# A change to a kernel

A Trainium2 kernel in raw Bass. Each change is traced through the code before it is run; then its result is given, and at the end why.

## The inputs

From the reference program:

~~~python
kernel_name = 'mk_adaln_ffn_d4_seqx_r8_f31e35'
~~~

The reference program's inputs, by name, type and shape:

~~~text
x: float32 [128, 32, 128]
cond_1024: float32 [128, 128]
L0_cond_W_router: float32 [8, 256]
L0_cond_router_bias: float32 [8]
L0_cond_s_w1: float32 [2, 256, 128]
L0_cond_s_w3: float32 [2, 256, 128]
L0_cond_s_w2: float32 [2, 128, 256]
L0_cond_r_w1: float32 [8, 128, 128]
L0_cond_r_w2: float32 [8, 128, 128]
L0_ffn_gate_w: float32 [128, 8]
L0_ffn_w1: float32 [8, 128, 512]
L0_ffn_w2: float32 [8, 512, 128]
L1_cond_Wx: float32 [128, 512]
L1_cond_Wh: float32 [128, 512]
L1_cond_b: float32 [512]
L1_ffn_w1: float32 [512, 128]
L1_ffn_conv_w: float32 [512, 1, 3]
L1_ffn_conv_b: float32 [512]
L1_ffn_w2: float32 [128, 512]
L2_cond_Wx: float32 [128, 128]
L2_cond_Wh: float32 [128, 128]
L2_cond_b: float32 [128]
L2_ffn_W1: float32 [512, 128]
L2_ffn_b1: float32 [512]
L2_ffn_W2: float32 [128, 512]
L2_ffn_b2: float32 [128]
L3_cond_W: float32 [128, 256]
L3_cond_b: float32 [128]
L3_cond_alpha: float32 [128]
L3_ffn_W_r: float32 [128, 128]
L3_ffn_W_k: float32 [128, 128]
L3_ffn_W_v: float32 [128, 128]
L3_ffn_mu_r: float32 [128]
L3_ffn_mu_k: float32 [128]
~~~

## The kernel

This version passes the check below. Parts that the changes do not touch are left out, as marked.

~~~python
from contextlib import ExitStack
import concourse.bass as bass
from concourse import mybir
F32 = mybir.dt.float32
BF16 = mybir.dt.bfloat16
F32R = mybir.dt.float32r
U32 = mybir.dt.uint32
ALU = mybir.AluOpType
ACT = mybir.ActivationFunctionType
X = mybir.AxisListType.X
N, T, C = 128, 32, 128
P = 128
TOK = N * T
NTILE = TOK // P
SEQ_TILE = P // T
E = 8
BANK = 512
HS_TILES = 4
CHUNK = 512
NCHUNK = TOK // CHUNK
TILES_CHUNK = CHUNK // P
CAP = 2 * T // E
H0 = 512
HT = H0 // P
SLOT_TILE = SEQ_TILE * E * CAP
SLOT_E = SEQ_TILE * CAP
GROUPS = 4
TILES_GROUP = NTILE // GROUPS
SLOT_GE = TILES_GROUP * SLOT_E
# ... lines 30 to 32 left out
def ds(start, size):
    return bass.ds(start, size)
def build_program(nc, t, out):
# ... lines 36 to 38 left out
    def sem(name):
        return ctx.enter_context(nc.semaphore(name))
    with ctx:
        pe, act, dve, pool, sp = nc.tensor, nc.scalar, nc.vector, nc.gpsimd, nc.sync
        bank = [ctx.enter_context(nc.psum_tensor(f"bank{i}", [P, BANK], F32)) for i in range(8)]
        xT = sb("xT", [P, TOK])
# ... lines 45 to 48 left out
        ident = sb("ident", [P, P])
# ... lines 50 to 69 left out
        with ExitStack() as layer0:
# ... lines 71 to 220 left out
            th = [sb0(f"th{k}", [P, CHUNK]) for k in range(2)]
            pb = [sb0(f"pb{k}", [P, CHUNK]) for k in range(2)]
            gl = [in_x1(f"gl{k}", k * CHUNK, CHUNK) for k in range(2)]
            hidden = [sb0(f"hidden{k}", [P, CHUNK]) for k in range(3)]
# ... lines 225 to 239 left out
            ctok_low0 = sb0("ctok_low0", [P, CHUNK], F32R)
# ... lines 241 to 246 left out
            hidden_hl = [[sbb(f"hidden{u}_{k}", [P, CHUNK], F32R) for k in ("high", "low")] for u in range(3)]
            x_hl = [[sbb(f"x{par}_{k}", [P, CHUNK], F32R) for k in ("high", "low")] for par in range(2)]
            s_split, s_whi, s_xs = sem("s_split"), sem("s_whi"), sem("s_xs")
            def split(hl, src, done, count):
                high, low = hl
                dve.tensor_copy(high[:, :], src).then_inc(done, 1)
                dve.wait_ge(done, count)
                return dve.tensor_tensor(low[:, :], src, high[:, :].bitcast(F32), ALU.subtract).then_inc(done, 1)
# ... lines 255 to 264 stand in the diff
                pe.matmul(dst, wh[:, cols], vl[:, :], start=False, stop=False)
                return pe.matmul(dst, wl[:, cols], vh[:, :], start=False, stop=stop)
            s_ab, s_th, s_p, s_q = sem("s_ab"), sem("s_th"), sem("s_p"), sem("s_q")
            s_r, s_gelu, s_gg = sem("s_r"), sem("s_gelu"), sem("s_gg")
            s_hi, s_lo, s_down = sem("s_hi"), sem("s_lo"), sem("s_down")
            s_gr, s_acc, s_tr, s_ct, s_sc, s_sce = ([sem("s_gr0"), sem("s_gr1")], sem("s_acc"), sem("s_tr"), sem("s_ct"),
                                                    sem("s_sc"), sem("s_sce"))
            NSH, NRO = HS_TILES, E
            UNITS = [u for j in range(NSH) for u in (("sh", j), ("ro", 2 * j), ("ro", 2 * j + 1))]
            NUNITS, LEAD_B = len(UNITS), 3
            ab_bank, r_bank, acc_bank = [(bank[0], bank[1]), (bank[2], bank[3])], bank[4:6], bank[6:8]
            def first_products(c, par, unit, last=False):
                kind, j = unit
                cols = slice(j * P, (j + 1) * P)
                if unit == UNITS[0]:
                    pe.wait_ge(s_xs, 2 * c + 2)
                if kind == "sh":
                    k = c * NSH + j
                    for b, w in zip(ab_bank[j % 2], (sw1_hl, sw3_hl)):
                        if b is ab_bank[j % 2][0] and not (below(c, 1) and j < 2):
                            pe.wait_ge(s_q, k - 1)
                        product(b[:, :], w, cols, x_hl[par], True, True).then_inc(s_ab, 1)
                else:
                    k = c * NRO + j
                    if not (below(c, 1) and j < 2):
                        pe.wait_ge(s_gelu if below(c, 1) else s_gg, k - 1)
                    product(r_bank[j % 2][:, :], rw1_hl, cols, x_hl[par], True, True).then_inc(s_r, 1)
            def hidden_free(c, u):
                if not (below(c, 1) and u < 3):
                    dve.wait_ge(s_lo, c * NUNITS + (u - 2))
            def hidden_high(c, u, unit):
                kind, j = unit
                if kind == "sh":
                    act.wait_ge(s_q, c * NSH + j + 1)
                else:
                    act.wait_ge(s_gg, c * NRO + j + 1)
# ... lines 301 to 311 stand in the diff
                                   ALU.subtract).then_inc(s_lo, 1)
            def second_product(c, par, u, unit):
                kind, j = unit
                if u == 0 and not (below(c, 2)):
                    pe.wait_ge(s_sce, c - 1)
                pe.wait_ge(s_lo, c * NUNITS + (u + 1))
                product(acc_bank[par][:, :], sw2_hl if kind == "sh" else rw2_hl, slice(j * P, (j + 1) * P),
                        hidden_hl[u % 3], u == 0, u == NUNITS - 1).then_inc(s_down, 1)
            def chunk_transposes(c, par):
                pe.wait_ge(s_acc, c + 1)
                for i in range(TILES_CHUNK):
                    mm = pe.transpose(acc_bank[par][:, i * P:(i + 1) * P], cst[:, i * P:(i + 1) * P], ident[:, :])
                mm.then_inc(s_tr, 1)
            def chunk_scores(c, par, last=False):
                if not last:
                    pe.wait_ge(s_ct, c + 1)
                dst = bank[5] if last else acc_bank[par]
                for i in range(TILES_CHUNK):
                    mm = pe.matmul(dst[:, i * E:(i + 1) * E], cst[:, i * P:(i + 1) * P], gate_w[:, :],
                                   start=True, stop=True)
                mm.then_inc(s_sc, 1)
            def chunk_evacuate(c, par):
                act.wait_ge(s_down, (c + 1) * NUNITS)
                if not (below(c, 1)):
                    act.wait_ge(s_sc, c)
                act.copy(cst[:, :], acc_bank[par][:, :]).then_inc(s_acc, 1)
            def chunk_store_tokens(c, par):
                dve.wait_ge(s_tr, c + 1)
                dve.tensor_copy(ctok[:, ds(c * TILES_CHUNK, TILES_CHUNK), :].rearrange("p i k -> p (i k)"),
                                acc_bank[par][:, :]).then_inc(s_ct, 1)
            def chunk_store_scores(c, par, last=False):
                src = bank[5] if last else acc_bank[par]
# ... lines 344 to 346 left out
            def load_gate_rows(c, par):
                sp.wait_ge(s_gg, (c - 1) * NRO)
# ... lines 349 to 353 left out
            def shared_on_vector(c, u, j):
# ... lines 355 to 361 left out
                dve.tensor_tensor(hidden[u % 3][:, :], pb[j % 2][:, :], ab_bank[j % 2][1][:, :], ALU.mult).then_inc(s_q, 1)
            def routed_gelu(c, j):
                act.wait_ge(s_r, c * NRO + j + 1)
                act.activation(r_bank[j % 2][:, :], r_bank[j % 2][:, :], ACT.Gelu).then_inc(s_gelu, 1)
            def routed_gated(c, par, j, u):
                dve.wait_ge(s_gelu, c * NRO + j + 1)
                dve.tensor_tensor(hidden[u % 3][:, :].rearrange("p (i k) -> p i k", k=P),
                                  r_bank[j % 2][:, :].rearrange("p (i k) -> p i k", k=P),
                                  gate_rows[par][:, :, j, :], ALU.mult).then_inc(s_gg, 1)
            CHOICE_CHUNK, LAST_GATHER = 5, (8, 9, 10, 11)
            def chunk(c, par, last=False):
                n = len(UNITS)
                units = UNITS
                for u in range(n):
# ... lines 376 to 379 left out
                    if c == CHOICE_CHUNK + 1 and u == 0:
# ... lines 381 to 383 left out
                    elif not last:
# ... lines 385 to 391 left out
                    if c == CHOICE_CHUNK and u == 7:
# ... lines 393 to 396 left out
                    if last and u in LAST_GATHER:
                        if u == LAST_GATHER[0]:
                            pe.wait_ge(s_q, NCHUNK * NSH)
                        gather_product(LAST_GATHER.index(u))
                for u, (kind, j) in enumerate(units):
                    if kind == "sh":
                        k = c * NSH + j
# ... lines 404 to 414 stand in the diff
                    if u == 3 and not last:
                        x_high(c + 1, 1 - par)
# ... lines 417 to 422 stand in the diff
                if last:
                    hidden_high(c, n - 1, units[n - 1])
                    for q in range(3):
                        gather_copy(q, (0,), act, s_gx)
                for u in range(n):
                    hidden_low(c, u)
                    if u == 6 and not last:
                        x_low(c + 1, 1 - par)
# ... lines 431 to 446 stand in the diff
                        chunk_store_scores(0, 0)
                    if u == (10 if last else 9):
                        chunk_store_scores(c - 1, 1 - par)
                    if c == CHOICE_CHUNK - 1 and u == 10:
                        choice_scores(0)
                    if c == CHOICE_CHUNK and u == 3:
                        choice_probs(0)
                    if last and u in (1, 2):
# ... lines 455 to 462 stand in the diff
                        choice_tables(0, None, (3,))
# ... lines 464 to 473 stand in the diff
                    load_gate_rows(c + 1, 1 - par)
                if c == 2:
                    sp.wait_ge(s_gtc, 3)
                    sp.dma_start(g_dram[192:256, :], gatesT[0:64, 0, :]).then_inc(s_ga, 16)
                    sp.wait_ge(s_ga, 48)
                if c == CHOICE_CHUNK:
                    choice_store(0)
                if c == CHOICE_CHUNK + 1:
# ... lines 482 to 486 left out
            def load_expert(c):
                sp.dma_start(w1[:, ds(c, 1), :], t["f_w1"][:, ds(c, 1), :]).then_inc(s_wffn, 16)
                sp.dma_start(w2[:, ds(c, 1), :, :], t["f_w2"][:, ds(c, 1), :, :]).then_inc(s_wffn, 16)
            s_sel, s_l2, s_l2m, s_lg, s_exp = sem("s_sel"), sem("s_l2"), sem("s_l2m"), sem("s_lg"), sem("s_exp")
            s_da, s_gb, s_gt, s_gtc, s_ga = sem("s_da"), sem("s_gb"), sem("s_gt"), sem("s_gtc"), sem("s_ga")
# ... lines 492 to 497 left out
            V_RO0, V_RO1 = 2 * NSH, 2 * NSH + NRO
            PART0, PART1, PART2 = (0, 8, 4, 5, 31), (8, 24, 4, 5, 78), (24, 32, 3, 2, 109)
            first_r = bank[0:2]
            s_warm = sem("s_warm")
            def split_moe(k):
                hl, w = MOE[k]
                act.wait_ge(s_wmoe[k], 16)
                if hl is sw2_hl:
                    act.mul(w[:, :], w[:, :], 1.0 / 16.0).then_inc(s_sw2, 1)
                    act.wait_ge(s_sw2, 1)
                act.copy(hl[0][:, :], w[:, :]).then_inc(s_whi, 1)
            def split_moe_low(k, half=None):
# ... lines 510 to 513 left out
                ins = pool.tensor_tensor(hl[1][:, cols], w[:, cols], hl[0][:, cols].bitcast(F32), ALU.subtract)
                ins.then_inc(s_split, 1)
            def logits(lo, hi):
                for i in range(lo, hi):
                    mm = pe.matmul(ps_logit[:, i * E:(i + 1) * E], xT[:, i * P:(i + 1) * P], wr_x[:, :],
                                   start=False, stop=True, skip_group_check=True)
                return mm
            def gate_columns(j):
                if j >= 2:
                    pe.wait_ge(s_gg, j - 1)
                for i in range(TILES_CHUNK):
                    mm = pe.transpose(bank[2 + j % 2][:, i * P:(i + 1) * P], gates[:, i, j:j + 1].to_broadcast([P, P]),
                                      ident[:, :])
                mm.then_inc(s_gb, 1)
# ... lines 528 to 532 left out
            def first_shared():
                for k, (b, (wh, wl)) in enumerate(zip(ab_bank[0], (sw1_hl, sw3_hl))):
                    pe.wait_ge(s_whi, k + 1)
                    pe.matmul(b[:, :], wh[:, 0:P], x_hl[0][0][:, :], start=True, stop=False)
                    if k == 0:
                        pe.wait_ge(s_xs, 2)
                    pe.matmul(b[:, :], wh[:, 0:P], x_hl[0][1][:, :], start=False, stop=False)
            def first_shared_low():
                for k, (b, (wh, wl)) in enumerate(zip(ab_bank[0], (sw1_hl, sw3_hl))):
                    pe.wait_ge(s_split, k + 1)
                    pe.matmul(b[:, :], wl[:, 0:P], x_hl[0][0][:, :], start=False, stop=True).then_inc(s_ab, 1)
# ... lines 544 to 706 left out
            def part_views(part):
                lo, hi, b, _, _ = part
# ... lines 709 to 715 left out
            def route_bias(part):
                lo, hi = part[0:2]
# ... lines 718 to 741 left out
            def route_chosen(part):
                lo, hi = part[0:2]
# ... lines 744 to 747 left out
            def route_share(part):
                lo, hi = part[0:2]
# ... lines 750 to 756 left out
            def route_gates(part):
                lo, hi = part[0:2]
# ... lines 759 to 781 left out
            def first_chunks_dve():
# ... lines 783 to 831 left out
                for j in range(NRO):
# ... lines 833 to 835 left out
                    routed_gated(1, 1, j, V_RO1 + j)
                    if j == 0:
                        dve.wait_ge(s_gg, NRO)
# ... lines 839 to 853 left out
            def first_low(v):
                pool.wait_ge(s_hi, v + 1)
                pool.tensor_tensor(hidden_hl[v % 3][1][:, :], hidden[v % 3][:, :], hidden_hl[v % 3][0][:, :].bitcast(F32),
                                   ALU.subtract).then_inc(s_lo, 1)
            def first_chunks_pool():
# ... lines 859 to 864 left out
                x_low(1, 1)
                first_low(2)
                first_low(3)
                for v in range(4, 2 * NUNITS):
# ... lines 869 to 876 stand in the diff
                sp.wait_ge(s_gtc, 1)
                sp.dma_start(g_dram[32:64, :], gatesT[0:32, 0, :]).then_inc(s_ga, 16)
                sp.wait_ge(s_ga, 16)
# ... lines 880 to 885 left out
            s_dc, s_ac, s_pc, s_vc = sem("s_dc"), sem("s_ac"), sem("s_pc"), sem("s_vc")
            s_sr, s_srt, s_slots = sem("s_sr"), sem("s_srt"), sem("s_slots")
# ... lines 888 to 890 left out
            def dve_c(ins):
                step_c[0] += 1
                ins.then_inc(s_dc, 1)
# ... lines 894 to 896 left out
            def choice_scores(h):
# ... lines 898 to 900 left out
                dve_c(dve.tensor_tensor(sc, sc, mx.to_broadcast([P, HALF, E]), ALU.subtract))
# ... lines 902 to 911 left out
            def choice_transpose(h, dst):
                pe.wait_ge(s_dc, h * TABLES + PROBS)
                pe.transpose(dst[:, 0:P], tiles_of(sel, h).rearrange("p i e -> p (i e)"), ident[:, :]).then_inc(s_pc, 1)
            def choice_tables(h, src, sequences=range(SEQ_TILE)):
# ... lines 916 to 918 left out
                for b in sequences:
                    seq = probT[:, h, b * T:(b + 1) * T]
# ... lines 921 to 938 left out
            def slots_transpose(h, dst):
                pe.wait_ge(s_sr, 32 * (h + 1))
                for k in range(2):
                    mm = pe.transpose(dst[:, k * NTILE:(k + 1) * NTILE], slot_rows[h][k][:, :], ident[0:NTILE, 0:NTILE])
                mm.then_inc(s_srt, 1)
# ... lines 944 to 948 left out
            HALF_TILES = 4
            h_bank, y_bank, m_bank = bank[0:4], bank[4:6], bank[6:8]
            LEAD = 3
# ... lines 952 to 957 stand in the diff
            ctok_hl0 = [(in_x1("ctok0_high", 0, 512, F32R)[:, :], in_x1("ctok0_low", 512, 512, F32R)[:, :]),
                        (in_x1("ctok1_high", 1536, 512, F32R)[:, :], ctok_low0[:, :])]
            xin_parts = [[nc.alloc_sbuf_tensor_at(f"xin{half}_{part_name}", [P, E * SLOT_GE], F32R,
                                                  offset=at_big + 4 * (2 * half + k) * E * SLOT_GE)[:, :]
                          for k, part_name in enumerate(("high", "low"))] for half in range(2)]
# ... lines 963 to 983 left out
            def tokens_high(eng, g, par):
                k = 2 * g + par
                if g >= 2:
                    eng.wait_ge(s_ga2, 2 * k - 2)
                eng.wait_ge(s_cs, 2 * k)
                cast = eng.copy if eng is act else eng.tensor_copy
                cast(tokens(g, par)[0], half_tokens(g, par)).then_inc(s_cs, 1)
            def tokens_low(g, par):
                k = 2 * g + par
                high, low = tokens(g, par)
                dve.wait_ge(s_cs, 2 * k + 1)
                if g >= 2:
                    dve.wait_ge(s_ga2, 2 * k - 2)
                dve.tensor_tensor(low, half_tokens(g, par), high.bitcast(F32), ALU.subtract).then_inc(s_cs, 1)
            def gather_banks(q):
                return m_bank if q >= 4 else bank[2:4] if q % 2 else bank[0:2]
            def gather_product(q):
# ... lines 1001 to 1004 left out
                if free > 0:
                    pe.wait_ge(s_gx, free)
                    pe.wait_ge(s_gxl, min(free, 4))
                for i in range(2):
                    tile = 2 * b + i
                    slots = slice(tile * SLOT_TILE, (tile + 1) * SLOT_TILE)
                    for half, dst in zip(tokens(g, par), gather_banks(q)):
                        mm = pe.matmul(dst[:, i * SLOT_TILE:(i + 1) * SLOT_TILE], half[:, tile * C:(tile + 1) * C],
                                       chosen(g, par)[:, slots], start=True, stop=True)
                mm.then_inc(s_ga2, 1)
            def gather_copy(q, parts, eng, done):
                g, par, b = q // 4, (q // 2) % 2, q % 2
                eng.wait_ge(s_ga2, q + 1)
                at = (par * HALF_TILES + 2 * b) * SLOT_E
                cast = eng.copy if eng is act else eng.tensor_copy
                for k in parts:
                    dst = xin(g, k).rearrange("p (e s) -> p e s", e=E)[:, :, at:at + 2 * SLOT_E]
                    cp = cast(dst.rearrange("p e (i s) -> p e i s", i=2),
                              gather_banks(q)[k][:, :].rearrange("p (i e s) -> p e i s", i=2, e=E))
                cp.then_inc(done, 1)
            def expert_split(k):
                e = k % E
                if k >= 2:
                    dve.wait_ge(s_h, 2 * k - 2)
                high, low = w1_hl[e % 2]
                dve.tensor_copy(high[:, :], w1[:, e, :]).then_inc(s_es, 1)
                dve.wait_ge(s_es, 2 * k + 1)
                dve.tensor_tensor(low[:, :], w1[:, e, :], high[:, :].bitcast(F32), ALU.subtract).then_inc(s_es, 1)
            def expert_up(w):
# ... lines 1034 to 1043 left out
                for i in range(2):
                    ht = 2 * b + i
                    mm = product(h_bank[w % 4][:, i * SLOT_GE:(i + 1) * SLOT_GE], w1_hl[e % 2],
                                 slice(ht * P, (ht + 1) * P), x_parts, True, True)
                mm.then_inc(s_h, 1)
            def expert_down(w):
                e, b = (w % U2) // 2, w % 2
                pe.wait_ge(s_hg, w + 1)
                if b == 0 and w >= 4:
                    pe.wait_ge(s_ye, w // 2 - 1)
                for i in range(2):
                    ht = 2 * b + i
                    mm = pe.matmul(y_bank[e % 2][:, 0:SLOT_GE], w2[:, e, ht, :], hb[w % 4][:, i * SLOT_GE:(i + 1) * SLOT_GE],
                                   start=(ht == 0), stop=(ht == HT - 1))
                mm.then_inc(s_y2, 1)
# ... lines 1059 to 1077 left out
            yT = sb0("yT", [P, TILES_GROUP, E, SLOT_E])
            ysl = sb0("ysl", [P, 2 * TILES_GROUP, P])
            scat = sb0("scat", [P, 2 * TILES_GROUP, P])
            yflat = yT[:, :, :, :].rearrange("p i e k -> p (i e k)")
            slot_flat = slot_cols[:, :, :].rearrange("p a b -> p (a b)")
            GATHER_AFTER = {5: 0, 7: 1, 9: 2, 11: 3}
            def slots_turn(g, h):
                for b in range(2):
                    n = 4 * g + 2 * h + b
                    if h == 0 and b == 0:
                        pe.wait_ge(s_ye, g * E + E // 2)
                        if g == 0:
                            pe.wait_ge(s_sum, MEANS)
                        if g == 1:
                            pe.wait_ge(s_slots, 2)
                        if g < GROUPS - 1:
                            pe.wait_ge(s_gx, 4 * (g + 2))
                        elif g:
                            pe.wait_ge(s_res, 2 * g)
                    elif h == 1:
                        pe.wait_ge(s_ye, (g + 1) * E)
                        pe.wait_ge(s_yl, n - 1)
                    for i in range(4):
                        block = 2 * (4 * b + i) + h
                        mm = pe.transpose(m_bank[b][:, i * P:(i + 1) * P], yflat[:, block * P:(block + 1) * P], ident[:, :])
                    mm.then_inc(s_yt, 1)
            def slots_out(g, h):
                for b in range(2):
                    act.wait_ge(s_yt, 4 * g + 2 * h + b + 1)
                    if g and h == 0 and b == 0:
                        act.wait_ge(s_so, 2 * g)
                    dst = ysl[:, 8 * b:8 * b + 8, :].rearrange("p (i h) k -> p i h k", h=2)[:, :, h, :]
                    act.copy(dst, m_bank[b][:, :].rearrange("p (i k) -> p i k", k=P)).then_inc(s_yl, 1)
            def scatter(g, b):
                pe.wait_ge(s_yl, 4 * g + 3 + b)
                pe.wait_ge(s_st, 2 * g + b + 1)
                for i in range(4):
                    tile = 4 * b + i
                    for h in range(2):
# ... lines 1117 to 1124 stand in the diff
                                  m_bank[b][:, :].rearrange("p (n t) -> p n t", t=T)[:, :, t0:t1], ALU.add
                                  ).then_inc(s_res, 1)
            def scatter_tables(g, blocks):
                for k in blocks:
                    if k == 0 and g:
                        dve.wait_ge(s_so, 2 * g)
                    col = g * (2 * TILES_GROUP) + k
                    ins = dve.tensor_scalar(scat[:, k, :], iota_tok[:, :], slot_flat[:, col:col + 1],
                                            slot_flat[:, col + 2 * NTILE:col + 2 * NTILE + 1], ALU.is_equal, ALU.mult)
                    if k % E == E - 1:
                        ins.then_inc(s_st, 1)
            def output_copy(g, e):
                dve.wait_ge(s_y2, g * U2 + 2 * e + 2)
                if g and e == 0:
                    dve.wait_ge(s_yt, 4 * g - 2)
                if g and e == E // 2:
                    dve.wait_ge(s_yt, 4 * g)
                dve.tensor_copy(yT[:, :, e, :], y_bank[e % 2][:, 0:SLOT_GE].rearrange("p (i k) -> p i k", k=SLOT_E)
                                ).then_inc(s_ye, 1)
            def group_sp(g):
                if g == 0:
                    sp.wait_ge(s_down, NCHUNK * NUNITS)
                if g < GROUPS - 1:
# ... lines 1148 to 1154 left out
            def group_pe(g):
                for u in range(U2):
                    w = g * U2 + u
                    if w + LEAD < GROUPS * U2:
# ... lines 1159 to 1161 left out
                    if g == 0 and u == 4:
                        pe.wait_ge(s_ye, 1)
                        choice_transpose(1, y_bank[0][:, SLOT_GE:SLOT_GE + P])
# ... lines 1165 to 1167 left out
                    if g and u == 0:
                        slots_turn(g - 1, 1)
                    if g and u == 2:
                        scatter(g - 1, 0)
                        scatter(g - 1, 1)
                    if g == 0 and u == 1:
                        slots_transpose(0, m_bank[0])
                    if g < GROUPS - 1 and u in GATHER_AFTER:
# ... lines 1176 to 1179 left out
                        if g and q % 4 == 0:
                            pe.wait_ge(s_res, 2 * g)
                        gather_product(q)
                    if g == 0 and u == 12:
                        pe.wait_ge(s_gx, 8)
                        weight_total(m_bank[1][:, 0:4])
# ... lines 1186 to 1193 stand in the diff
                    act.wait_ge(s_h, w + 1)
                    if w >= 4:
                        act.wait_ge(s_y2, w - 3)
                    act.activation(hb[w % 4][:, :], h_bank[w % 4][:, :], ACT.Gelu).then_inc(s_hg, 1)
                    if g == 0 and u == 1:
                        choice_exp(1)
                    if g < GROUPS - 1 and u in (2, 6):
# ... lines 1201 to 1217 stand in the diff
                        if e in (1, 3):
# ... lines 1219 to 1229 stand in the diff
                    if g == 0 and e == 2:
                        choice_tables(1, y_bank[0][:, SLOT_GE:SLOT_GE + P], (0, 1))
                    if g == 0 and e == 3:
                        choice_tables(1, None, (2, 3))
# ... lines 1234 to 1236 left out
                    if g == 0 and e == 6:
                        weight_means(m_bank[1][:, 0:4])
                    if g == 1 and e == 6:
                        slots_copy(1, m_bank[0])
            for eng in (pe, dve):
                eng.wait_ge(s_down, NCHUNK * NUNITS)
# ... lines 1243 to 1245 left out
            for g in range(GROUPS):
                group_sp(g)
                group_pe(g)
                group_act(g)
                group_dve(g)
                if g == 0:
                    prepare_weights()
# ... lines 1253 to 1264 stand in the diff
                residual(GROUPS - 1, b, FIRST_STEPS, T)
        with ExitStack() as layers:
            def sb1(name, shape, dt=F32):
                return layers.enter_context(nc.sbuf_tensor(name, shape, dt))
            NPAIR = T // 2
            gates_t, tc = sb1("gates_t", [P, 5, N]), sb1("tc", [P, N])
            products, hL = sb1("products", [P, 2, N]), sb1("hL", [P, 2, N])
            mx1, m1, sc1 = sb1("mx1", [P, T]), sb1("m1", [P, T]), sb1("sc1", [P, T])
            mx2, m2, sc2, m2w = sb1("mx2", [P, T]), sb1("m2", [P, T]), sb1("sc2", [P, T]), sb1("m2w", [P, T])
# ... lines 1274 to 1281 left out
            h3 = sb1("h3", [P, T + 1, N])
# ... lines 1283 to 1292 left out
            c_init = sem("c_init")
            c_gh, c_tg, c_products, c_cell, c_tc, c_hL = (sem(f"c_{n}") for n in (
                "gh", "tg", "products", "cell", "tc", "hL"))
            c_hn, c_mx1, c_m1, c_sc1, c_v1, c_qT, c_q1T = (sem(f"c_{n}") for n in (
                "hn", "mx1", "m1", "sc1", "v1", "qT", "q1T"))
            c_taps, c_conv, c_th, c_hs, c_mx2, c_m2, c_sc2 = (sem(f"c_{n}") for n in (
                "taps", "conv", "th", "hs", "mx2", "m2", "sc2"))
            c_v2, c_q2, c_q2n, c_q2T, c_y, c_ys, c_yT, c_x2 = (sem(f"c_{n}") for n in (
                "v2", "q2", "q2n", "q2T", "y", "ys", "yT", "x2"))
            c_rnn, c_h2, c_h2hi, c_h2lo, c_down, c_x3 = (sem(f"c_{n}") for n in (
                "rnn", "h2", "h2hi", "h2lo", "down", "x3"))
            c_up, c_g2 = [sem("c_up0"), sem("c_up1")], [sem("c_g20"), sem("c_g21")]
            c_leak, c_g3, c_p3, c_pre3, c_h3, c_diff, c_xr, c_xk = (sem(f"c_{n}") for n in (
                "leak", "g3", "p3", "pre3", "h3", "diff", "xr", "xk"))
            c_rk, c_tr, c_kr, c_kk, c_v, c_o1, c_out, s_out = (sem(f"c_{n}") for n in (
# ... lines 1308 to 1320 left out
            def last(v):
# ... lines 1322 to 1328 left out
            def bank_up(v, half):
                return bank[3] if v < PAIRS or (v == PAIRS and half == 0) else bank[(0, 1, 2)[2 * (v - PAIRS) + half - 1]]
# ... lines 1331 to 1336 left out
            def dve_init():
                dve.wait_ge(s_h, U2 * GROUPS)
                dve.wait_ge(s_es, 2 * GROUPS * E)
# ... lines 1340 to 1342 left out
            def act_init():
                act.wait_ge(s_h, U2 * GROUPS)
                act.copy(h2[:, 3, :], condT[:, :]).then_inc(c_init, 1)
                act.copy(ident_bf[:, :], ident[:, :]).then_inc(c_init, 1)
            def pool_init():
                pool.wait_ge(s_h, U2 * GROUPS)
                pool.memset(xr[:, 0, 0:1], 0.0).then_inc(c_init, 1)
                pool.memset(xk[:, 0, 0:1], 0.0).then_inc(c_init, 1)
            def gate_bias(t):
                if has(t):
                    if t:
                        pe.wait_ge(c_tg, t)
                    pe.matmul(ps_gates[:, :], lstm_bias[:, :], sel_lstm[:, :], start=True, stop=False,
# ... lines 1356 to 1361 stand in the diff
                        pe.matmul(ps_gates[:, q * N:(q + 1) * N], lstm_wx[:, q * P:(q + 1) * P], x1[:, t, :],
                                  start=False, stop=False, skip_group_check=True)
            def gate_h(t):
                if has(t):
                    if t:
                        pe.wait_ge(c_hL, t)
                    for q in range(4):
# ... lines 1369 to 1374 stand in the diff
                    if t >= 2:
                        pe.wait_ge(c_q1T, t // 2)
                    pe.transpose(ps_hn[:, t % 2, :], hL[:, t % 2, :], ident[:, :]).then_inc(c_hn, 1)
            def turn_q1(t):
                if has(t):
                    pe.wait_ge(c_v1, 2 * (t // 2) + 2)
                    pe.transpose(ps_qT[:, t % 2, :], v1[:, t % 2, :], ident[:, :]).then_inc(c_qT, 1)
            def up_tap(t, j):
                k = 3 * t + j
                if has(t) and 1 <= k < 3 * T - 1:
# ... lines 1385 to 1390 left out
            def turn_q2(t):
                if has(t):
# ... lines 1393 to 1397 left out
                    for f in range(HT):
                        mm = pe.transpose(ps_q2T[:, f * P:(f + 1) * P], q2[:, (t // 2) % 2, t % 2, f * P:(f + 1) * P],
                                          ident_bf[:, :])
                    mm.then_inc(c_q2n, 1)
            def down1(t):
                if has(t):
# ... lines 1404 to 1406 left out
                    for f in range(HT):
                        mm = pe.matmul(ps_y, q2T[:, t % 2, f, :], ffn1_w2[:, f, :], start=(f == 0), stop=(f == HT - 1))
                    mm.then_inc(c_y, 1)
            def turn_y(t):
                if has(t):
                    pe.wait_ge(c_ys, t + 1)
                    pe.transpose(ps_yT, ys[:, t % 2, :], ident[:, :]).then_inc(c_yT, 1)
# ... lines 1414 to 1420 left out
            def up2(v, half):
                if has_block(v):
# ... lines 1423 to 1428 left out
                    else:
                        pe.wait_ge(c_h2, last(v) + 1)
                        if v == PAIRS and half == 0:
                            pe.wait_ge(c_x3, v)
                        elif v == PAIRS:
                            pe.wait_ge(c_tg, T)
                        else:
                            pe.wait_ge(c_conv, 3 * T - 2)
                    for i in range(2):
                        f = 2 * half + i
                        w, dst = ffn2_w1[:, f * P:(f + 1) * P], bank_up(v, half)[:, i * width(v) * N:(i + 1) * width(v) * N]
                        if v < PAIRS:
                            pe.matmul(dst, w, h2_high[:, :, :].rearrange("p s n -> p (s n)"), start=True, stop=False)
                            mm = pe.matmul(dst, w, h2_low[:, :, :].rearrange("p s n -> p (s n)"), start=False, stop=True)
                        else:
                            mm = pe.matmul(dst, w.bitcast(F32), h2[:, last(v) % 4, :], start=True, stop=True)
                    mm.then_inc(c_up[half], 1)
            def down2(v):
                if has_block(v):
                    pe.wait_ge(c_g2[0], v + 1)
                    pe.wait_ge(c_g2[1], v + 1)
                    for f in range(HT):
                        mm = pe.matmul(bank_down(v), ffn2_w2[:, f, :], part(g2[:, f, :, :], v),
# ... lines 1452 to 1635 left out
            def quantise_hs(p):
                if has_pair(p):
# ... lines 1638 to 1640 left out
                    dve.tensor_scalar(q2[:, p % 2, :, :], v2[:, :, :], MAGIC, 127.0, ALU.subtract, ALU.min).then_inc(c_q2, 1)
# ... lines 1642 to 1659 left out
            def shift_diff(v):
                if has_block(v):
                    dve.wait_ge(c_h3, last(v) + 1)
# ... lines 1663 to 1665 left out
                    dve.tensor_tensor(part(diff, v), steps(h3, v, 1), steps(h3, v), ALU.subtract).then_inc(c_diff, 1)
            def mix(v, dst, mu, done):
                if has_block(v):
# ... lines 1669 to 1671 left out
                    dve.scalar_tensor_tensor(part(dst, v), part(diff, v), mu[:, 0:1], steps(h3, v),
                                             ALU.mult, ALU.add).then_inc(done, 1)
# ... lines 1674 to 1684 left out
            def split_h2(p):
                if has_pair(p):
                    src = h2[:, 2 * (p % 2):2 * (p % 2) + 2, :]
                    pool.wait_ge(c_h2, 2 * p + 2)
                    if p:
                        pool.wait_ge(c_up[1], p)
                    pool.tensor_copy(h2_high[:, :, :], src).then_inc(c_h2hi, 1)
                    pool.wait_ge(c_h2hi, p + 1)
# ... lines 1693 to 1699 stand in the diff
            TURNS = 17
            def pe_program():
                ready(pe)
                for q in range(TURNS):
# ... lines 1704 to 1953 left out
                tanh_r(16)
                square_k(16)
            def dve_program():
# ... lines 1957 to 1967 stand in the diff
                    inverse_h(q - 3)
                    gate_products(2 * (q - 2))
                    result(q - 11)
                    new_cell(2 * (q - 2))
                    conv_next(2 * (q - 4) + 1)
# ... lines 1973 to 1978 stand in the diff
                    max_hs(q - 5)
                    conv_last(2 * (q - 4) + 1)
                    step_hs(q - 5)
                    gate_products(2 * (q - 2) + 1)
                    inverse_hs(q - 5)
                    new_cell(2 * (q - 2) + 1)
                    conv_next(2 * (q - 3))
# ... lines 1986 to 1991 stand in the diff
                    max_h(q - 2)
                    quantise_hs(q - 5)
                    gated3(2 * (q - 8) + 1)
# ... lines 1995 to 2194 left out
~~~

## The check

Each version is built for the chip and then run in the instruction-level simulator with its race detector on. The run must end, and the outputs must be finite and agree with the reference within bounds. A version can fail by a data race, a semaphore race, a deadlock, NaN or inf, wrong values, a read of memory that it has not written, or a refusal by the build. The simulator fills memory that was never written with NaN and refuses most reads of bytes that still belong to an earlier tile.

## Change 1, to the kernel above

~~~diff
--- before.py
+++ after.py
@@ -255,10 +255,13 @@
             def x_high(c, par):
                 act.wait_ge(s_r, (c - 1) * NRO)
                 act.copy(x_hl[par][0][:, :], xT[:, ds(c * CHUNK, CHUNK)]).then_inc(s_xs, 1)
-            def x_low(c, par):
+            def x_low(c, par, half=None):
                 pool.wait_ge(s_xs, 2 * c + 1)
-                pool.tensor_tensor(x_hl[par][1][:, :], xT[:, ds(c * CHUNK, CHUNK)], x_hl[par][0][:, :].bitcast(F32),
-                                   ALU.subtract).then_inc(s_xs, 1)
+                a, n = (0, CHUNK) if half is None else (half * CHUNK // 2, CHUNK // 2)
+                ins = pool.tensor_tensor(x_hl[par][1][:, a:a + n], xT[:, ds(c * CHUNK + a, n)],
+                                         x_hl[par][0][:, a:a + n].bitcast(F32), ALU.subtract)
+                if half != 0:
+                    ins.then_inc(s_xs, 1)
             def product(dst, w_hl, cols, v_hl, start, stop):
                 (wh, wl), (vh, vl) = w_hl, v_hl
                 pe.matmul(dst, wh[:, cols], vh[:, :], start=start, stop=False)
@@ -301,11 +304,14 @@
                 if not (below(c, 1) and u < 3):
                     act.wait_ge(s_down, c * NUNITS + (u - 2))
                 act.copy(hidden_hl[u % 3][0][:, :], hidden[u % 3][:, :]).then_inc(s_hi, 1)
-            def hidden_high_beside(c):
-                dve.wait_ge(s_q, c * NSH + 1)
-                dve.wait_ge(s_hi, c * NUNITS)
-                dve.wait_ge(s_down, c * NUNITS - 2)
-                dve.tensor_copy(hidden_hl[0][0][:, :], hidden[0][:, :]).then_inc(s_hi, 1)
+            def hidden_high_beside(c, u):
+                if u == 0:
+                    dve.wait_ge(s_q, c * NSH + 1)
+                else:
+                    dve.wait_ge(s_gg, c * NRO + 1)
+                dve.wait_ge(s_hi, c * NUNITS + u)
+                dve.wait_ge(s_down, c * NUNITS + u - 2)
+                dve.tensor_copy(hidden_hl[u][0][:, :], hidden[u][:, :]).then_inc(s_hi, 1)
             def hidden_low(c, u):
                 pool.wait_ge(s_hi, c * NUNITS + (u + 1))
                 pool.tensor_tensor(hidden_hl[u % 3][1][:, :], hidden[u % 3][:, :], hidden_hl[u % 3][0][:, :].bitcast(F32),
@@ -404,11 +410,11 @@
                         act.wait_ge(s_ab, 2 * k + 1)
                         act.wait_ge(s_p, k - 1)
                         act.activation(th[j % 2][:, :], ab_bank[j % 2][0][:, :], ACT.Tanh, scale=0.5).then_inc(s_th, 1)
-                    else:
+                    elif not (c == CHOICE_CHUNK and u == 1):
                         routed_gelu(c, j)
                     if u == 0:
                         hidden_high(c - 1, n - 1, UNITS[n - 1])
-                    elif not (c == CHOICE_CHUNK and u == 1 or last and u == n - 1):
+                    elif not (c == CHOICE_CHUNK and u in (1, 2) or last and u == n - 1):
                         hidden_high(c, u - 1, units[u - 1])
                     if u == 2:
                         chunk_evacuate(c - 1, 1 - par)
@@ -417,6 +423,7 @@
                     if c == 3 and u == 0:
                         store_turned(acc_bank[par][0:64, 0:P], 2)
                     if c == CHOICE_CHUNK and u == 0:
+                        routed_gelu(c, 0)
                         choice_exp(0)
                     if last and u == n - 2:
                         hidden_high(c, n - 2, units[n - 2])
@@ -431,16 +438,15 @@
                 for u, (kind, j) in enumerate(units):
                     if kind == "sh":
                         shared_on_vector(c, u, j)
-                        if c == CHOICE_CHUNK and u == 0:
-                            hidden_high_beside(c)
                     else:
                         if j == 0:
                             dve.wait_ge(s_gr[par], 16 * (c // 2) if par == 0 else 16 * ((c // 2) + 1))
                         hidden_free(c, u)
                         routed_gated(c, par, j, u)
+                    if c == CHOICE_CHUNK and u < 2:
+                        hidden_high_beside(c, u)
                     if last and u == 6:
                         tokens_high(dve, 0, 1)
-                        tokens_low(0, 1)
                     if u == 6:
                         chunk_store_tokens(c - 1, 1 - par)
                     if c == 2 and u == 0:
@@ -455,8 +461,8 @@
                         gather_onehot(0, u - 1)
                     if last and u == 3:
                         tokens_high(dve, 0, 0)
-                    if last and u == 5:
-                        tokens_low(0, 0)
+                    if last and u in (5, 8):
+                        tokens_low(0, u // 8)
                     if c == CHOICE_CHUNK and u >= 9:
                         choice_tables(0, acc_bank[1 - par][:, P:2 * P], (u - 9,))
                     if c == CHOICE_CHUNK + 1 and u == 1:
@@ -464,10 +470,11 @@
                     if c == CHOICE_CHUNK + 1 and u == 4:
                         choice_rows(0)
                 if last:
-                    gather_copy(0, (1,), dve, s_gxl)
+                    for q in range(2):
+                        gather_copy(q, (1,), dve, s_gxl)
                     dve.wait_ge(s_wffn, 32 * E)
                     expert_split(0)
-                    for q in range(1, 4):
+                    for q in range(2, 4):
                         gather_copy(q, (1,), dve, s_gxl)
                     expert_split(1)
                 if not last:
@@ -869,8 +876,8 @@
                     first_low(v)
                     if v in (7, 9):
                         split_moe_low(4, v // 9)
-                    if v == V_RO1 - 3:
-                        x_low(2, 0)
+                    if v in (V_RO1 - 3, V_RO1 + 2):
+                        x_low(2, 0, v // V_RO1)
             def first_chunks_sp():
                 load_expert(0)
                 load_expert(1)
@@ -952,6 +959,7 @@
             U2 = 2 * E
             s_ld, s_oh, s_cs, s_ga2, s_gx = [sem("s_ld0"), sem("s_ld1")], sem("s_oh"), sem("s_cs"), sem("s_ga2"), sem("s_gx")
             s_res, s_es, s_gxl = sem("s_res"), sem("s_es"), sem("s_gxl")
+            s_yl1, s_ye1, s_rest = sem("s_yl1"), sem("s_ye1"), sem("s_rest")
             s_h, s_hg, s_y2, s_y, s_ye, s_yt, s_yl, s_st, s_so = (sem(n) for n in (
                 "s_h", "s_hg", "s_y2", "s_y", "s_ye", "s_yt", "s_yl", "s_st", "s_so"))
             onehot0 = [in_x1(f"onehot0{par}", 2048 + par * 1024, 1024, F32R)[:, :] for par in range(2)]
@@ -1117,8 +1125,51 @@
                         mm = pe.matmul(m_bank[b][:, i * P:(i + 1) * P], ysl[:, 2 * tile + h, :], scat[:, 2 * tile + h, :],
                                        start=(h == 0), stop=(h == 1))
                 mm.then_inc(s_so, 1)
+            def scatter_early(b):
+                g = GROUPS - 1
+                pe.wait_ge(s_yl, 4 * g + b + 1)
+                pe.wait_ge(s_st, 2 * g + b + 1)
+                for i in range(4):
+                    tile = 4 * b + i
+                    pe.matmul(m_bank[b][:, i * P:(i + 1) * P], ysl[:, 2 * tile, :], scat[:, 2 * tile, :],
+                              start=(i == 0), stop=False, skip_group_check=True)
+            def scatter_late(b, t0, t1, done):
+                if t0 == 0:
+                    pe.wait_ge(s_yl if b == 0 else s_yl1, 4 * GROUPS - 1 if b == 0 else 1)
+                for i in range(4):
+                    tile = 4 * b + i
+                    mm = pe.matmul(m_bank[b][:, i * P:(i + 1) * P].rearrange("p (n t) -> p n t", t=T)[:, :, t0:t1],
+                                   ysl[:, 2 * tile + 1, :],
+                                   scat[:, 2 * tile + 1, :].rearrange("p (n t) -> p n t", t=T)[:, :, t0:t1],
+                                   start=False, stop=(t1 == T), skip_group_check=True)
+                mm.then_inc(done, 1)
+            def slots_turn_late():
+                g = GROUPS - 1
+                pe.wait_ge(s_hg, GROUPS * U2)
+                for b in range(2):
+                    pe.wait_ge(s_ye if b == 0 else s_ye1, GROUPS * E if b == 0 else 1)
+                    for i in range(4):
+                        block = 2 * (4 * b + i) + 1
+                        mm = pe.transpose(h_bank[b][:, i * P:(i + 1) * P], yflat[:, block * P:(block + 1) * P], ident[:, :])
+                    mm.then_inc(s_yt, 1)
+            def slots_out_late(b):
+                eng, done = ((act, s_yl), (dve, s_yl1))[b]
+                eng.wait_ge(s_yt, 4 * GROUPS - 1 + b)
+                dst = ysl[:, 8 * b:8 * b + 8, :].rearrange("p (i h) k -> p i h k", h=2)[:, :, 1, :]
+                cast = eng.copy if eng is act else eng.tensor_copy
+                cast(dst, h_bank[b][:, :].rearrange("p (i k) -> p i k", k=P)).then_inc(done, 1)
+            def output_copy_last():
+                for eng, done, lo in ((dve, s_ye, 0), (act, s_ye1, TILES_GROUP // 2)):
+                    hi = lo + TILES_GROUP // 2
+                    eng.wait_ge(s_y2, GROUPS * U2)
+                    cast = eng.copy if eng is act else eng.tensor_copy
+                    cast(yT[:, lo:hi, E - 1, :], y_bank[(E - 1) % 2][:, lo * SLOT_E:hi * SLOT_E].rearrange(
+                        "p (i k) -> p i k", k=SLOT_E)).then_inc(done, 1)
             def residual(g, b, t0=0, t1=T):
-                dve.wait_ge(s_so, 2 * g + b + 1)
+                if g == GROUPS - 1 and t0:
+                    dve.wait_ge(s_rest, b + 1)
+                else:
+                    dve.wait_ge(s_so, 2 * g + b + 1)
                 n0 = g * (TILES_GROUP * SEQ_TILE) + b * 16
                 dve.tensor_tensor(x1[:, t0:t1, n0:n0 + 16].rearrange("p t n -> p n t"),
                                   xT[:, n0 * T:(n0 + 16) * T].rearrange("p (n t) -> p n t", t=T)[:, :, t0:t1],
@@ -1186,8 +1237,10 @@
                     if g == 1 and u == 12:
                         pe.wait_ge(s_gx, 12)
                         slots_transpose(1, m_bank[0])
-                    if u == 14:
+                    if u == (10 if g == GROUPS - 1 else 14):
                         slots_turn(g, 0)
+                    if g == GROUPS - 1 and u in (13, 14):
+                        scatter_early(u - 13)
             def group_act(g):
                 for u in range(U2):
                     w = g * U2 + u
@@ -1201,17 +1254,22 @@
                         tokens_high(act, g + 1, u // 4)
                     if g and u == 3:
                         slots_out(g - 1, 1)
+                    if g == GROUPS - 1 and u == 12:
+                        slots_out(g, 0)
                     if g < GROUPS - 1 and u - LEAD in GATHER_AFTER:
                         gather_copy(4 * (g + 1) + GATHER_AFTER[u - LEAD], (0, 1), act, s_gx)
                 if g == 0:
                     act.wait_ge(s_sum, MEANS)
-                slots_out(g, 0)
+                if g < GROUPS - 1:
+                    slots_out(g, 0)
             def group_dve(g):
                 for e in range(E):
                     k = g * E + e
                     if k == 0:
                         expert_split(2)
                     if g and e == 1:
+                        if k + 3 < GROUPS * E:
+                            expert_split(k + 3)
                         residual(g - 1, 0)
                         residual(g - 1, 1)
                     if g < GROUPS - 1:
@@ -1219,11 +1277,15 @@
                             tokens_low(g + 1, e // 2)
                         if e in (2, 4):
                             gather_onehot(g + 1, e // 2 - 1)
-                    if e >= 4:
-                        scatter_tables(g, range(4 * (e - 4), 4 * (e - 3)))
-                    if k + 3 < GROUPS * E:
+                    tables_at = 2 if g == GROUPS - 1 else 4
+                    if tables_at <= e < tables_at + 4:
+                        scatter_tables(g, range(4 * (e - tables_at), 4 * (e - tables_at + 1)))
+                    if k + 3 < GROUPS * E and not (g and e == 1):
                         expert_split(k + 3)
-                    output_copy(g, e)
+                    if k + 1 < GROUPS * E:
+                        output_copy(g, e)
+                    else:
+                        output_copy_last()
                     if g == 0 and e == 0:
                         choice_probs(1)
                         slots_copy(0, m_bank[0])
@@ -1253,12 +1315,12 @@
                 if g == GROUPS - 2:
                     for k in range(3):
                         load_tap(k)
-            slots_turn(GROUPS - 1, 1)
-            slots_out(GROUPS - 1, 1)
+            FIRST_STEPS = 4
+            slots_turn_late()
             for b in range(2):
-                scatter(GROUPS - 1, b)
+                slots_out_late(b)
+                scatter_late(b, 0, FIRST_STEPS, s_so)
             PREPARED = step_p[0]
-            FIRST_STEPS = 4
             def residual_first(b):
                 residual(GROUPS - 1, b, 0, FIRST_STEPS)
             def residual_rest(b):
@@ -1356,6 +1418,8 @@
                               skip_group_check=True)
             def gate_x(t):
                 if has(t):
+                    if t == 0:
+                        pe.wait_ge(s_res, 2 * GROUPS)
                     if t == FIRST_STEPS:
                         all_steps(pe)
                     for q in range(4):
@@ -1369,6 +1433,8 @@
                         mm = pe.matmul(ps_gates[:, q * N:(q + 1) * N], lstm_wh[:, q * P:(q + 1) * P],
                                        hL[:, (t - 1) % 2, :], start=False, stop=True, skip_group_check=True)
                     mm.then_inc(c_gh, 1)
+                    if t < 2:
+                        scatter_late(t, FIRST_STEPS, T, s_rest)
             def turn_h(t):
                 if has(t):
                     pe.wait_ge(c_hL, t + 1)
@@ -1693,7 +1759,8 @@
                     pool.tensor_tensor(h2_low[:, :, :], src, h2_high[:, :, :].bitcast(F32), ALU.subtract).then_inc(c_h2lo, 1)
             def ready(eng):
                 eng.wait_ge(s_prep, PREPARED)
-                eng.wait_ge(s_res, 2 * GROUPS)
+                if eng is not pe:
+                    eng.wait_ge(s_res, 2 * GROUPS)
                 eng.wait_ge(c_init, INITS)
             def all_steps(eng):
                 eng.wait_ge(s_res, 2 * GROUPS + 2)
@@ -1957,11 +2024,10 @@
                 dve_init()
                 residual_first(0)
                 residual_first(1)
-                residual_rest(0)
-                residual_rest(1)
                 ready(dve)
-                all_steps(dve)
                 for q in range(TURNS):
+                    if q == 3:
+                        all_steps(dve)
                     leaked3(2 * (q - 9) + 1)
                     new_x3(q - 8)
                     silu(q - 5)
@@ -1973,6 +2039,8 @@
                     shift_diff(q - 9)
                     new_x2(2 * (q - 6))
                     new_h(2 * (q - 2))
+                    if q == 2:
+                        residual_rest(0)
                     gated3(2 * (q - 8))
                     conv_here(2 * (q - 4) + 1)
                     leaked3(2 * (q - 8))
@@ -1986,6 +2054,8 @@
                     new_x2(2 * (q - 6) + 1)
                     mix(q - 9, xk, mu_k, c_xk)
                     new_h(2 * (q - 2) + 1)
+                    if q == 2:
+                        residual_rest(1)
                     mix(q - 9, xr, mu_r, c_xr)
                     gated_value(q - 10)
                     conv_here(2 * (q - 3))
~~~

### Trace

1. The hunks in order.
- `x_low` gains halves: `x_hl[par][1]`, `s_xs`.
- `hidden_high_beside(c, u)` also serves u = 1: `hidden_hl[u][0]`, `s_gg`, `s_hi`, `s_down`.
- ACT in chunk 5: `routed_gelu(c, 0)` moves before `choice_exp(0)`; `hidden_high` of unit 1 is dropped.
- DVE: the beside copy at u = 0 and 1; `tokens_low(0, 1)` moves from u = 6 to u = 8 (`s_cs`).
- `gather_copy(1, (1,))` moves before `expert_split(0)` (`s_gxl`).
- Pool: `x_low(2, 0)` is split over v = 13 and 18.
- New semaphores `s_yl1`, `s_ye1`, `s_rest`.
- New `scatter_early`, `scatter_late` (banks 6, 7), `slots_turn_late`, `slots_out_late` (banks 0, 1), `output_copy_last` (bank 5); `residual` waits on `s_rest`.
- Group 3: `slots_turn` at u = 10, `slots_out` at u = 12, tables from e = 2; in groups 1 to 3, `expert_split` before `residual`.
- Tail: late turn, late out, late scatter of steps 0:4.
- `gate_x(0)` takes over PE's `s_res` wait; `gate_h(0)` and `gate_h(1)` issue the remaining scatter.
- `residual_rest` moves to q = 2, `all_steps(dve)` to q = 3.

2. `x_low` halves. V_RO1 = 16; 13 // 16 = 0 and 18 // 16 = 1. Both halves wait for `s_xs` ≥ 5, cover columns 0:256 and 256:512, and only half 1 increments, giving 6, the value of `pe.wait_ge(s_xs, 2 * c + 2)` at c = 2. Both halves run on the same partitions in Pool's FIFO, so each core finishes half 0 first. PE's order in the first chunks is left out.

3. Chunk 5, with c·NUNITS = 60 and c·NRO = 40. `hidden_high(4, 11)` brings `s_hi` to 60. DVE at u = 0 waits `s_q` 21, `s_hi` 60, `s_down` 58 and gives 61. At u = 1 `routed_gated` waits `s_gelu` 41, which the moved gelu gives. The copy waits `s_gg` 41, `s_hi` 61, `s_down` 59 and gives 62. Are the old readers of `hidden_hl[1][0]` (unit 58) done? `s_down` 59 covers PE and `hidden_free(5, 1)` with `s_lo` 59 covers Pool. ACT's increment to 63 waits `s_gg` 42, from a DVE instruction behind the copy in a strict FIFO queue. The counts stay in sequence.

4. `s_cs` on DVE in the last chunk: high at u = 3 gives 1, low at u = 5 gives 2, high at u = 6 waits 2 and gives 3, low at u = 8 waits 3 and gives 4. The waits of `gather_product` on it are left out. The `s_gxl` copies keep the order q = 0, 1, 2, 3.

5. Group 3, early half. U2 = 16, SLOT_E = 32, SLOT_GE = 256.
- `slots_turn(3, 0)` waits `s_ye` 28 and `s_res` 6. `s_ye` 28 is `output_copy(3, 3)`, needing `s_y2` 56 from w = 55 (u = 7), issued before u = 10. It gives `s_yt` 13, 14.
- Even blocks of `yflat` are experts 0 to 3, so later copies of experts 4 to 7 touch other bytes.
- `slots_out(3, 0)` waits 13, 14 and `s_so` 6 and gives `s_yl` 13, 14.
- `scatter_early(0)` waits `s_yl` 13, `s_st` 7; `scatter_early(1)` waits 14 and 8. Tables run e = 2 to 5, block 7 at e = 3 and block 15 at e = 5, after `dve.wait_ge(s_so, 2 * g)`. DVE reaches e = 5 after `s_y2` 58 (u = 9). No cycle forms.

6. Accumulation in banks 6 and 7. Do four groups in one bank destroy each other? `start=(i == 0)` clears the bits of the whole bank, the other three matmuls find clear bits, overwrite their own columns and set them, and `scatter_late` with `start=False` adds on columns t0:t1 of each sequence. The ranges 0:4 and 4:32 cover each column once. This is the first idiom that the Trainium skill, page PSUM — Partial Sum Buffer, gives for a shared bank.

7. `output_copy_last`, k = 31. TILES_GROUP // 2 = 4 and `y_bank[(E - 1) % 2]` = bank[5] for both passes of the loop.
- DVE: `eng.wait_ge(s_y2, GROUPS * U2)` = 64, then reads bank 5, columns 0:128, all 128 partitions.
- ACT: the same wait for 64, then reads bank 5, columns 128:256, all 128 partitions.

Does anything order the two reads? ACT's preceding instruction is the gelu of w = 63, which the last `expert_down` itself waits for through `s_hg`. ACT therefore stands at the `s_y2` wait, and it waits on neither `s_ye` nor any other DVE count. DVE's preceding instruction is `output_copy(3, 6)` on bank 4, released at `s_y2` 62, and DVE does not wait on `s_ye1`. One increment, 63 to 64, releases both engines onto one bank. The Trainium skill, page PSUM — Partial Sum Buffer, states that two engines on one bank and quadrant collide, a ScalarE read against a VectorE read included, and on disjoint columns as well. All four quadrants are shared here. The pair is unordered on every schedule.

8. Late turn. `pe.wait_ge(s_hg, GROUPS * U2)` frees banks 0 and 1. b = 0 reads blocks 1, 3, 5, 7 (tiles 0 to 3) after `s_ye` 32; b = 1 reads tiles 4 to 7 after `s_ye1` 1 as well. `s_yt` becomes 15, 16. ACT reads bank 0 at 15 and DVE reads bank 1 at 16: separate banks. `scatter_late` waits `s_yl` 15 and `s_yl1` 1 and gives `s_so` 7, 8, the values of `residual_first`. DVE reads bank 6 while PE writes bank 7.

9. Remaining scatter. PE writes bank 6 after `gate_h(0)`; `gate_x(0)` has waited `s_res` 8, so both first residuals have left banks 6 and 7. `residual_rest(b)` waits `s_rest` 1, 2 and gives `s_res` 9, 10. `gate_x(4)` needs 10, and it lies behind `gate_bias(4)`, which needs `c_tg` 4, long after `gate_h(1)`. `gate_bias(0)` now precedes the `s_res` wait; the bank of `ps_gates` is left out.

10. Lifetime of `ysl` and `scat`. Both come from `sb0` under `layer0`, and the call in `gate_h` reads them inside `layers`, after that stack has closed. Tensors of `sb1` may take the same bytes, which could give an unordered write or a refused read. The addresses are left out, so this stays a possibility, and in the run it lies after step 7. The other users of banks 6 and 7 in the second part are left out too.

11. Weighing. Steps 2 to 6, 8 and 9 close on printed waits. Step 7 is a certain fault: ACT and DVE read bank 5 under the same wait with no order between them, at the end of group 3. Step 10 is possible only, and comes later. The check is expected to stop at `output_copy_last` with a PSUM bank conflict; a pass needs the detector to let two reads on disjoint columns through and the `sb1` tensors to miss `ysl` and `scat` or to be ordered behind the reads.

Verdict before the run: it fails with a data race (chance of passing: 17 in 100).

### Result

The version failed with a data race.

~~~text
PsumBankConflict: PSUM bank conflict (core 0): Activation READ(bank5) and the earlier DVE READ(bank5) both use PSUM bank 5, partitions 0-31, and nothing orders them: the earlier instruction is DVE instruction #493 and engine Activation is only synchronized with DVE instructions through #491.
Prior Instruction I-4451 : DVE TensorCopy wait:S[s_y2]>=64 out=[dt.float32@yT_set+224:[[2048, 128], [256, 4], [1, 32]]] in=[dt.float32@bank5_set:[[512, 128], [1, 128]]]  update:S[s_ye]++1
Current Instruction I-4453 : ACT TensorCopy wait:S[s_y2]>=64 out=[dt.float32@yT_set+1248:[[2048, 128], [256, 4], [1, 32]]] in=[dt.float32@bank5_set+128:[[512, 128], [1, 128]]]  update:S[s_ye1]++1
~~~

## Trying a fix

Step 7 found it: Activation instruction I-4453 reads bank5 columns 128:256 beside DVE instruction I-4451 on columns 0:128, both released by s_y2 64. A partition split in output_copy_last keeps both engines on disjoint quadrants; each late transpose then needs s_ye 32 and s_ye1 1.

~~~diff
--- before.py
+++ after.py
@@ -1147,6 +1147,7 @@
                 g = GROUPS - 1
                 pe.wait_ge(s_hg, GROUPS * U2)
+                pe.wait_ge(s_ye, GROUPS * E)
+                pe.wait_ge(s_ye1, 1)
                 for b in range(2):
-                    pe.wait_ge(s_ye if b == 0 else s_ye1, GROUPS * E if b == 0 else 1)
                     for i in range(4):
                         block = 2 * (4 * b + i) + 1
@@ -1160,9 +1161,9 @@
                 cast(dst, h_bank[b][:, :].rearrange("p (i k) -> p i k", k=P)).then_inc(done, 1)
             def output_copy_last():
-                for eng, done, lo in ((dve, s_ye, 0), (act, s_ye1, TILES_GROUP // 2)):
-                    hi = lo + TILES_GROUP // 2
+                for eng, done, lo in ((dve, s_ye, 0), (act, s_ye1, P // 2)):
+                    hi = lo + P // 2
                     eng.wait_ge(s_y2, GROUPS * U2)
                     cast = eng.copy if eng is act else eng.tensor_copy
-                    cast(yT[:, lo:hi, E - 1, :], y_bank[(E - 1) % 2][:, lo * SLOT_E:hi * SLOT_E].rearrange(
+                    cast(yT[lo:hi, :, E - 1, :], y_bank[(E - 1) % 2][lo:hi, 0:SLOT_GE].rearrange(
                         "p (i k) -> p i k", k=SLOT_E)).then_inc(done, 1)
             def residual(g, b, t0=0, t1=T):
~~~

DVE reads partitions 0:64 of bank 5 and ACT reads 64:128, so no quadrant is shared, and the message counts conflicts by quadrant. PE waits for both halves before any late transpose; neither copy waits on PE beyond s_y2 64, so no cycle forms. The open risk is later: ysl and scat are read from gate_h after layer0 has closed, and their addresses against sb1 tensors are left out, as are later users of banks 6 and 7. Chance of passing: 60 in 100.

The patched version passed the check.

The run confirms that two readers of bank 5 on separate quadrants pass; the patched version was not run on a chip. The patch cures the fault and keeps ACT and DVE free to copy side by side. Given up is the early start of the b = 0 late transposes after DVE's copy alone. Each transpose now reads both partition halves, so both waits are needed. No hunk was tested alone.

## Why change 1 failed

The deciding rule comes from the Trainium skill, page PSUM — Partial Sum Buffer: two engines must not use one bank and quadrant at once, read against read and disjoint columns included, while different quadrants may be accessed together. Before the change `output_copy` on DVE took the whole `0:SLOT_GE` range alone. A chip would be harmed too (not run): that page reports a collision error and mostly wrong data for colliding readers.

The trace in hindsight. Step 7 decided it, and it holds. Step 11 says too much with "close on printed waits", since steps 2, 4 and 9 each name a part that is left out. Steps 2 and 4 left PE's waits open on left-out lines, step 9 the bank of `ps_gates`, and step 10 the addresses. Step 10's possible second fault, `scatter_late` reading `ysl` and `scat` from `gate_h` after `layer0` has closed, has its lines unchanged in the patched version. The simulator raised nothing there, so the `sb1` tensors likely miss those bytes or are ordered behind the reads. The same pass supports the counts of steps 2 to 6, 8 and 9 for the simulator only, except how step 8 shares out `s_ye` 32 and `s_ye1` 1: in the patched version both waits stand before the b = 0 transposes.

To carry over. When a PSUM evacuation is split between ScalarE and VectorE, check that the two parts lie in different banks or quadrants, or that one engine waits on the other. Disjoint columns of one bank and quadrant under a shared wait can still collide, even for two reads.
